# A change to a kernel

A Trainium2 kernel in Tile. Each change is traced through the code before it is run; then its result is given, and at the end why.

## The inputs

From the reference program:

~~~python
kernel_name = 'mk_gnn_preln_d1_gnn_r8_0cdbfd'
_drawn_inputs = setup_inputs
def setup_inputs(seed: int=0):
    np.random.seed(seed)
    _w = jnp.asarray
    def _rec_inputs():
        import jax
        import jax.numpy as jnp
        _gk = jax.random.key(seed)
        x = -0.0008691 + 1 * jax.random.normal(jax.random.fold_in(_gk, 1), (6250, 128), jnp.float32)
        _s = jax.random.randint(jax.random.fold_in(_gk, 2), (100000,), 0, 6250, jnp.int32)
        _d = jax.random.randint(jax.random.fold_in(_gk, 3), (100000,), 0, 6250, jnp.int32)
        _loop = jnp.arange(6250, dtype=jnp.int32)
        src = jnp.concatenate([_s, _d, _loop])
        dst = jnp.concatenate([_d, _s, _loop])
        _o = jnp.argsort(dst, stable=True)
        src = src[_o]
        dst = dst[_o]
        return (x, src, dst)
    x, src, dst = _rec_inputs()
    def _L0_gnn_setup():
        import jax, jax.numpy as jnp
        import numpy as np
        N_NODES = 1250
        N_EDGES = 80000
        IN_CH = 128
        OUT_CH = 128
        key = jax.random.key(seed)
        k1, k2, k3, k4 = jax.random.split(key, 4)
        x = jax.random.normal(k1, (N_NODES, IN_CH), dtype=jnp.float32)
        edge_index = jax.random.randint(k2, (2, N_EDGES), 0, N_NODES, dtype=jnp.int64)
        bound = 1.0 / np.sqrt(2 * IN_CH)
        W = jax.random.uniform(k3, (OUT_CH, 2 * IN_CH), dtype=jnp.float32, minval=-bound, maxval=bound)
        b = jax.random.uniform(k4, (OUT_CH,), dtype=jnp.float32, minval=-bound, maxval=bound)
        return {'x': x, 'W': W, 'b': b, 'edge_index': edge_index}
    _L0_gnn_all = _L0_gnn_setup()
    _L0_gnn_in = {k: v for k, v in _L0_gnn_all.items() if k in ('W', 'b')}
    del _L0_gnn_all
    return {'x': x, 'src': src, 'dst': dst, 'L0_gnn_W': _L0_gnn_in['W'], 'L0_gnn_b': _L0_gnn_in['b']}
def setup_inputs(seed=0):
    import zlib
    import numpy as np
    out = dict(_drawn_inputs(seed))
    spreads = {}
    factors = {}
    for name, (base, spread) in spreads.items():
        noise = np.random.default_rng([zlib.crc32(name.encode()), seed]).standard_normal(out[name].shape)
        drawn = base * np.exp(spread * noise) if base else spread * noise
        out[name] = jnp.asarray(drawn.astype(out[name].dtype))
    for name, factor in factors.items():
        out[name] = (out[name] * factor).astype(out[name].dtype)
    return out
~~~

## The kernel

This version passes the check below. Parts that the changes do not touch are left out, as marked.

~~~python
import math
from contextlib import ExitStack
import concourse.bass as bass
import concourse.tile as tile
from concourse import mybir
from concourse.masks import make_identity
F32 = mybir.dt.float32
BF16 = mybir.dt.bfloat16
I32 = mybir.dt.int32
U32 = mybir.dt.uint32
I16 = mybir.dt.int16
F16 = mybir.dt.float16
F32R = mybir.dt.float32r
AF = mybir.ActivationFunctionType
ALU = mybir.AluOpType
PSUM = bass.MemoryType.PSUM
DRAM = bass.MemoryType.DRAM
P = 128
FMAX = float.fromhex("0x1.fffffep+127")
BMAX = float.fromhex("0x1p+125")
BIG = 1.0e38
EPS = 1e-5
MAGIC = 12582912.0
L = 125
LD = 49
WIN = 1792
REST = 512
LEAST = 256
KL = 440
HEAD = 64
SH = 43
U = 8
GB = 6
LEAD = 16
TL = 10
NEAR = 4
SQ = 25
def divisor_near(n, target, most):
    return min((d for d in range(1, most + 1) if n % d == 0), key=lambda d: abs(d - target))
def gnn_kernel(tc, x, src, dst, W, b, out):
    nc = tc.nc
    N, C = x.shape
    E = src.shape[0]
    Q = N // L
    assert C == P and Q * L == N and Q <= 50 and P * LD >= N and E >= WIN
    SB = divisor_near(E, max(math.isqrt(E), 1 + E // 400), 2048)
    NB = E // SB
    assert NB <= 512
    W2 = WIN
    NBLK = W2 // P
    assert W2 % P == 0
    NS = KL
    NG = NS // U
    assert NS % U == 0
    lo = [b * P * N // E - NEAR for b in range(NBLK)]
    WD = max((b + 1) * P * N // E + NEAR - lo[b] + 1 for b in range(NBLK))
    own = [(max(0, lo[b]), min(LD, lo[b] + WD)) for b in range(NBLK)]
    assert WD % 2 == 1 and all(a < z for a, z in own) and own[0][0] == 0 and own[-1][1] == LD
    assert all(own[b + 1][0] <= own[b][1] for b in range(NBLK - 1)) and 0 < SQ < Q
    KF = 64 + Q
    LASTD = N - (P - 1) * LD
    SPLIT = ((0, L // 16 * 16), (L // 16 * 16, L))
    V = nc.vector
    G_ = nc.gpsimd
    A_ = nc.scalar
    T_ = nc.tensor
    def at(ap, offset, pattern):
        return bass.AP(tensor=ap.tensor, offset=ap.offset + offset, ap=pattern)
    def gather(o, table, idx):
        return G_.indirect_dma_start(out=o, out_offset=None, in_=table,
                                     in_offset=bass.IndirectOffsetOnAxis(ap=idx, axis=0))
    def follow(later, earlier):
        tc.add_manual_dep(later.ins, earlier.ins.name,
                          mybir.DependencyInfo(mybir.DependencyClass.Sync, mybir.DependencyReason.DATA),
                          reason="pace")
    with ExitStack() as ctx:
        const = ctx.enter_context(tc.tile_pool(name="const", bufs=1))
        dram = ctx.enter_context(tc.tile_pool(name="dram", bufs=1, space=DRAM))
        Bt = dram.tile([N, C], F32, name="Bt")
        At = dram.tile([N, C], F32, name="At")
        SelD = dram.tile([KF, Q, L + 1], F16, name="SelD")
        M = dram.tile([P * NS + 1, C], F32, name="M")
        M0 = dram.tile([P * HEAD, C], F32, name="M0")
        rest_list = dram.tile([P * (REST + 8)], I32, name="rest_list")
        M_v = M[:P * NS].rearrange("(p k) c -> p k c", k=NS)
        M0_v = M0.rearrange("(p k) c -> p k c", k=HEAD)
        bad = const.tile([1, 1], I32, name="bad")
        ident = const.tile([P, P], F32, name="ident")
        with ExitStack() as body:
            body.enter_context(tc.manual_schedule())
            keep = body.enter_context(tc.tile_pool(name="keep", bufs=1))
            rows = body.enter_context(tc.tile_pool(name="rows", bufs=GB))
            identb = keep.tile([P, P], BF16, name="identb")
            Bp = keep.tile([L + 1, 2, Q, C], F32R, name="Bp")
            Sel = keep.tile([KF, Q, L + 1], F16, name="Sel")
            TQ = keep.tile([P, NBLK, P], BF16, name="TQ")
            TD = keep.tile([P, NBLK, P], BF16, name="TD")
            TV = keep.tile([P, NBLK, P], BF16, name="TV")
            Vf = [keep.tile([KF, TL * LD], F16, name=f"Vf{i}") for i in range(2)]
            vbias = keep.tile([Q, 3], F32, name="vbias")
            sbias = keep.tile([P, Q], F32, name="sbias")
            dd = keep.tile([P, LD, 1], BF16, name="dd")
            lob = keep.tile([P, NBLK], F32, name="lob")
            far = keep.tile([P, 1], F32, name="far")
            qq = keep.tile([P, Q - SQ, TL], BF16, name="qq")
            jj = keep.tile([P, WD, TL], BF16, name="jj")
            Diff = keep.tile([P, 2, P], F32, name="Diff")
            vs = keep.tile([P, TL // 2 * LD], F32, name="vs")
            ridx = keep.tile([P, NS], I32, name="ridx")
            sdl = keep.tile([P, REST], F32, name="sdl")
            slim = keep.tile([P, NS], F32, name="slim")
            badc = keep.tile([P, 16], F32, name="badc")
            ones = keep.tile([P, P], F32, name="ones")
            ends = keep.tile([P, LD], F32, name="ends")
            last_e = keep.tile([P, LD], I32, name="last_e")
            has = keep.tile([P, LD], F32, name="has")
            rowbase = keep.tile([P, 1], F32, name="rowbase")
            head_i = keep.tile([P, 2], I32, name="head_i")
            head = keep.tile([P, C], F32, name="head")
            tail = keep.tile([P, C], F32, name="tail")
            R48 = keep.tile([P, LD % U, C], F32, name="R48")
# ... lines 122 to 124 left out
            def gather_row():
                k = state["gathered"]
                state["gathered"] = k + 1
                i, j = divmod(k, U)
                if j == 0:
                    Gt[i] = rows.tile([P, U, C], F32, name="G")
                g = gather(Gt[i][:, j], Bt[:, :], ridx[:, k:k + 1])
                if k > LEAD and k % 2 == 0:
                    follow(g, steps[k - LEAD])
            def stream_step():
# ... lines 135 to 139 left out
                G = Gt[i]
# ... lines 141 to 149 left out
            def extract(d):
                g, j = divmod(d, U)
                if j == 0:
                    Rt.append(rows.tile([P, U, C], F32, name="G") if g < LD // U else R48)
                return gather(Rt[g][:, j], M[:, :], last_e[:, d:d + 1])
# ... lines 155 to 158 left out
            def onehots(t):
                if t >= len(tiles):
                    return [], []
                l0, nl = tiles[t]
                h = hots[t % 2]
                if t < 2:
                    oneh[t] = (h.tile([P, NBLK, Q + 1, TL], BF16, name="OHQ"),
                               h.tile([P, NBLK, WD, TL], BF16, name="OHD"))
                    G_.memset(oneh[t][0][:, :, 0], 1.0)
                else:
                    oneh[t] = oneh[t - 2]
                oq, od = oneh[t]
                ls = slice(l0, l0 + nl)
                def each(ap, b0, b1, n):
                    return at(ap, b0 * P + l0, [list(ap.ap[0]), [P, b1 - b0], [0, n], [1, nl]])
                def every(ap, b0, b1, n):
                    return at(ap, 0, [list(ap.ap[0]), [0, b1 - b0], [TL, n], [1, nl]])
                def sgn(a):
                    A_.activation(oq[:, :, a, :nl], TQ[:, :, ls], AF.Sign, scale=2.0, bias=sbias[:, a:a + 1])
                def is_q(b0, b1):
                    V.tensor_tensor(oq[:, b0:b1, SQ + 1:, :nl], each(TQ, b0, b1, Q - SQ), every(qq, b0, b1, Q - SQ),
                                    ALU.is_equal)
                def is_d():
                    V.tensor_tensor(od[:, :, :, :nl], each(TD, 0, NBLK, WD), every(jj, 0, NBLK, WD), ALU.is_equal)
                def val_of():
                    V.tensor_tensor(od[:, :, :, :nl], od[:, :, :, :nl], each(TV, 0, NBLK, WD), ALU.mult)
                def val_last():
                    def all_(ap):
                        return ap.rearrange("p (o b) -> p o b", o=1).to_broadcast([P, LD, NBLK])
                    od_last = oneh["last"] = accp.tile([P, LD, NBLK], BF16, name="od_last")
                    tdl = accp.tile([P, NBLK], BF16, name="tdl")
                    V.tensor_tensor(tdl, TD[:, :, P - 1], lob, ALU.subtract)
                    V.tensor_tensor(od_last, all_(tdl), dd.to_broadcast([P, LD, NBLK]), ALU.is_equal)
                    V.tensor_tensor(od_last, od_last, all_(TV[:, :, P - 1]), ALU.mult)
                half = NBLK // 2
                return [lambda a=a: sgn(a) for a in range(1, SQ + 1)], \
                       [lambda: is_q(0, half), lambda: is_q(half, NBLK), is_d, val_of] + \
                       [val_last] * (t == len(tiles) - 1)
            def products(t, bank):
                if t >= len(tiles):
                    return []
                l0, nl = tiles[t]
                n = cols[t]
                m = n // 2
                st = {}
                f = Vf[t % 2]
                def mat(k, b_, odd):
                    if k == 0 and b_ == 0 and not odd:
                        st["v"] = bank()
                    oq, od = oneh[t]
                    l = 2 * k + odd
                    d0, d1 = own[b_]
                    o = st["v"][64 * odd:64 * odd + Q + 1, k * LD + d0:k * LD + d1]
                    r = at(od, (b_ * WD + d0 - lo[b_]) * TL + l, [list(od.ap[0]), [TL, d1 - d0]])
                    if l0 + l == P - 1:
                        o = st["v"][64 * odd:64 * odd + Q + 1, k * LD:(k + 1) * LD]
                        r = oneh["last"][:, :, b_]
                    T_.matmul(o, oq[:, b_, :, l], r, start=k == 0 and b_ == 0, stop=b_ == NBLK - 1,
                              skip_group_check=True)
                def out_():
                    for r in (0, 64):
                        A_.copy(vs[r:r + Q + 1, :m], st["v"][r:r + Q + 1, :m])
                def diff():
                    for j in range(2):
                        T_.matmul(st["v"][:, j * m:j * m + m], Diff[:, j], vs[:, :m], start=True, stop=True)
                def rows_u():
                    A_.activation(f[:Q, :n], st["v"][:Q, :n], AF.Identity, bias=vbias[:, 0:1])
                def rows_t():
                    A_.activation(st["v"][:Q, :n], st["v"][:Q, :n], AF.Square, bias=vbias[:, 1:2])
                    A_.activation(f[64:64 + Q, :n], st["v"][:Q, :n], AF.Identity, scale=0.5, bias=vbias[:, 2:3])
                return [lambda k=k, b_=b_, o=o: mat(k, b_, o) for k in range(nl // 2) for b_ in range(NBLK)
                        for o in (0, 1)], [out_, diff, rows_u, rows_t]
            with ExitStack() as pre:
                pool = pre.enter_context(tc.tile_pool(name="pre", bufs=1))
                cmp_ = ExitStack()
                hots.append(hotx.enter_context(tc.tile_pool(name="hot0", bufs=1, side="right", reuse_waits="tile")))
                work = cmp_.enter_context(tc.tile_pool(name="work", bufs=3, side="right"))
                qa = pool.tile([P, W2], F32, name="qa")
                kk = pool.tile([P, REST], F32, name="kk")
                q16 = pool.tile([P, W2], BF16, name="q16")
                heads = pool.tile([P, 1], F32, name="heads")
                part0 = pool.tile([P, 2], F32, name="part0")
                w_sb = pool.tile([P, 2 * C], F32, name="w_sb")
                b_sb = pool.tile([1, C], F32, name="b_sb")
                nmr = pool.tile([L, Q], F32, name="nmr")
                bs = pool.tile([1, 2 * P - 1], F32, name="bs")
                lasts_f = sdl[:1, :NB]
                dl = pool.tile([P, WIN], BF16, name="dl")
                ps_d = pre.enter_context(tc.tile_pool(name="ps_d", bufs=1, space=PSUM))
                ps_t = pre.enter_context(tc.tile_pool(name="ps_t", bufs=1, space=PSUM))
                ps_m = pre.enter_context(tc.tile_pool(name="ps_m", bufs=3, space=PSUM))
                dup = ps_d.tile([P, W2], F32, name="dup")
                lasts_i = pool.tile([1, NB], I32, name="lasts_i")
# ... lines 252 to 257 left out
                def load_x(g, engines):
                    n = min(U, Q - g * U)
                    if g not in xg:
                        xg[g] = rows.tile([P, U, C], F32, name="G") if n == U else pool.tile([P, n, C], F32, name="xt")
                    for e, (p0, p1) in zip(engines, SPLIT):
                        e.dma_start(xg[g][p0:p1, :n], x_q[p0:p1, g * U:g * U + n])
# ... lines 264 to 268 left out
                thr = pool.tile([P, 1], F32, name="thr")
                G_.iota(thr, pattern=[[1, 1]], base=0, channel_multiplier=LD, allow_small_or_imprecise_dtypes=True)
                nthr = pool.tile([P, 1], F32, name="nthr")
                G_.iota(nthr, pattern=[[1, 1]], base=1, channel_multiplier=-LD, allow_small_or_imprecise_dtypes=True)
                mid25 = pool.tile([P, 1], F32, name="mid25")
# ... lines 274 to 276 left out
                eps = pool.tile([L, 1], F32, name="eps")
# ... lines 278 to 280 left out
                negid = pool.tile([P, P], F32R, name="negid")
                V.tensor_scalar_mul(negid, ident, -1.0)
                onesb = pool.tile([3, P], BF16, name="onesb")
                V.memset(onesb, 1.0)
                rr = pool.tile([KF, L + 1], F32, name="rr")
                part = pool.tile([KF, 1], F32, name="part")
                on = pool.tile([KF, 2], F32, name="on")
                r64 = pool.tile([KF, L + 1], F32, name="r64")
                cm = pool.tile([KF, L + 1], F16, name="cm")
                G_.iota(rr, pattern=[[1, L + 1]], base=-63, channel_multiplier=0, allow_small_or_imprecise_dtypes=True)
                dg = pool.tile([Q, 2, L + 1], F16, name="dg")
# ... lines 292 to 295 left out
                none = pool.tile([1, 3, C], F32, name="none")
# ... lines 297 to 309 left out
                p = ps_m.tile([P, 512], F32, name="pm")
                T_.matmul(p[:, :NB], ones[:1, :], lasts_f, start=True, stop=True)
                below = pool.tile([P, 1], F32, name="below")
                below_i = pool.tile([P, 1], I32, name="below_i")
                within = pool.tile([P, 1], F32, name="within")
                begin = pool.tile([P, 1], F32, name="begin")
                begin_i = pool.tile([P, 1], I32, name="begin_i")
# ... lines 317 to 320 left out
                dwin = pool.tile([P, WIN], I32, name="dwin")
                swin = pool.tile([P, WIN], I32, name="swin")
                blk = swin[:, :SB]
                gather(blk, dst.rearrange("(b s) -> b s", s=SB), below_i[:, 0:1])
                mids = work.tile([P, W2], BF16, name="mids", bufs=1)
# ... lines 326 to 331 left out
                stats = pool.tile([L, Q, 6], F32, name="stats")
                mv = pool.tile([L, Q, 2], F32, name="mv")
                rstd = pool.tile([L, Q], F32, name="rstd")
                def moments(g):
                    for q in range(g * U, min(g * U + U, Q)):
                        V.bn_stats(stats[:, q], xg[g][:L, q % U])
                def averages(g):
                    for q in range(g * U, min(g * U + U, Q)):
                        V.bn_aggr(mv[:, q], stats[:, q])
                def group(g):
                    return slice(g * U, min(g * U + U, Q))
                def scales_a(g):
                    A_.activation(rstd[:, group(g)], mv[:, group(g), 1], AF.Sqrt, bias=eps)
                def scales_b(g):
                    r = rstd[:, group(g)]
                    V.reciprocal(r, r)
                    V.scalar_tensor_tensor(nmr[:, group(g)], mv[:, group(g), 0], -1.0, r, op0=ALU.mult, op1=ALU.mult)
                w12 = pool.tile([P, C], F32, name="w12")
                V.tensor_sub(w12, w_sb[:, :C], w_sb[:, C:])
                bb = pool.tile([1, 3, C], BF16, name="bb")
                bl = pool.tile([1, C], F32, name="bl")
                b3 = pool.tile([3, 2, C], BF16, name="b3")
# ... lines 354 to 360 left out
                for g in range(3, 7):
                    n = min(U, Q - g * U)
                    xg[g] = rows.tile([P, U, C], F32, name="G") if g < GB else pool.tile([P, n, C], F32, name="xt")
# ... lines 364 to 379 left out
                pb = ps_m.tile([P, 512], F32, name="pm")
                T_.matmul(pb[:1, :P], begin, ident, start=True, stop=True)
                wT = pool.tile([P, 2 * C], F32, name="wT")
                p = ps_m.tile([P, 512], F32, name="pm")
# ... lines 384 to 420 left out
                lower = pool.tile([P, P], F32, name="lower")
# ... lines 422 to 437 left out
                KA = work.tile([P, 64 + W2], I16, name="KA", bufs=1)
                KB = work.tile([P, 64 + W2], I16, name="KB", bufs=1)
                nres = pool.tile([P, 1], F32, name="nres")
                base_i = pool.tile([P, 2], I32, name="base_i")
                def count(e, s):
                    for c0 in range(0, W2, 512):
                        c1 = min(c0 + 512, W2)
                        T_.matmul(dup[:, c0:c1], identb, e[:, c0:c1], start=s == 1, stop=s == SH + 2)
                def shift(s):
                    e = work.tile([P, W2], BF16, name="eq")
                    i1 = KB[:, 65 - s:65 - s + W2] if s % 2 else KA[:, 64 - s:64 - s + W2]
                    V.tensor_tensor(e, KA[:, 64:], i1, ALU.is_equal)
                    count(e, s)
                def deep():
                    s = SH + 1
                    e = work.tile([P, W2], BF16, name="eq")
                    V.memset(e[:, :s], 0.0)
                    V.tensor_tensor(e[:, s:], dl[:, s:], dl[:, :W2 - s], ALU.is_equal)
                    count(e, s)
                def off():
                    e = work.tile([P, W2], BF16, name="eq")
                    V.tensor_scalar(e, mids, far, None, op0=ALU.is_gt)
                    count(e, SH + 2)
                def turned(s, t, b0):
                    g = min(4, NBLK - b0)
                    pt = ps_m.tile([P, 4, P], BF16, name="ptb", tag="pm")
                    for j in range(g):
                        T_.transpose(pt[:, j], s[:, (b0 + j) * P:(b0 + j + 1) * P], identb)
                    if t is TD:
                        for j in range(g):
                            A_.activation(t[:, b0 + j], pt[:, j], AF.Identity, scale=1.0 / 64, bias=lob[:, b0 + j:b0 + j + 1])
                    else:
                        A_.copy(t[:, b0:b0 + g], pt[:, :g])
# ... lines 471 to 474 left out
                def move(i):
                    spans = {9: ((0, REST), (1024, W2 - 512)), 10: ((0, REST),)}.get(i, ((0, W2 - (1 << i)),))
                    for a, z in spans:
                        a1, z1 = a + (1 << i), z + (1 << i)
                        V.tensor_scalar(sh_[:, a:z], pk[:, a1:z1], 1 << (19 + i), None, op0=ALU.bitwise_and)
                        V.copy_predicated(pk[:, a:z], sh_[:, a:z], pk[:, a1:z1])
                def bases():
                    V.tensor_scalar(nres, csum[:, W2 - 1:W2], -1.0, float(W2), op0=ALU.mult, op1=ALU.add)
                    pn = ps_m.tile([P, 512], F32, name="pm")
# ... lines 484 to 493 left out
                def scatter(n):
                    G_.indirect_dma_start(out=rest_list.rearrange("(e o) -> e o", o=1),
                                          out_offset=bass.IndirectOffsetOnAxis(ap=base_i[:, n:n + 1], axis=0),
                                          in_=words[:, n * LEAST:(n + 1) * LEAST], in_offset=None)
                def spread():
                    for n in (1, 0):
                        c = slice(n * LEAST, (n + 1) * LEAST)
                        V.tensor_scalar(words[:, c], pk[:, c], 13, 63, op0=ALU.logical_shift_right, op1=ALU.bitwise_and)
                        V.tensor_tensor(sdl[:, c], words[:, c], kk[:, c], ALU.max)
                        V.tensor_scalar(words[:, c], sdl[:, c], thr, None, op0=ALU.add)
                        V.tensor_scalar(words[:, c], words[:, c], 13, None, op0=ALU.logical_shift_left)
                        V.tensor_scalar(pk[:, c], pk[:, c], 8191, None, op0=ALU.bitwise_and)
                        V.tensor_tensor(words[:, c], words[:, c], pk[:, c], ALU.bitwise_or)
                        scatter(n)
                    nc.sync.dma_start(parts, at(rest_list, 0, [[NS, P], [1, NS + 1]]))
# ... lines 509 to 522 left out
                lw = ln.enter_context(tc.tile_pool(name="lw", bufs=2))
                st = {}
                pts = ps_t.tile([P, 2, 2, P], F32, name="pt")
                def norm(i, j):
                    q = 2 * i + j
                    if j == 0:
                        st["xn", i] = lw.tile([L, 2, C], F32, name="xn")
                        st["pt", i] = pts[:, i % 2]
                    A_.activation(st["xn", i][:, j], xg[q // U][:L, q % U], AF.Identity, scale=rstd[:, q:q + 1],
                                  bias=nmr[:, q:q + 1])
                def turn(i):
                    for j in range(2):
                        T_.transpose(st["pt", i][:, j, :L], st["xn", i][:, j], ident[:L, :L])
                def relu(i):
                    st["hT", i] = lw.tile([P, 2, P], F32, name="hT")
                    A_.activation(st["hT", i][:, :, :L], st["pt", i][:, :, :L], AF.Relu)
                def weigh(i, j):
                    if j == 0:
                        st["pm", i] = ps_m.tile([P, 2, 2 * C], F32, name="pm")
                    pm = st["pm", i]
                    T_.matmul(pm[:L, j], st["hT", i][:, j, :L], wT, start=j == 0, stop=False, skip_group_check=True)
                    if j == 1:
                        T_.matmul(pm[:L, :, C:], onesb[:, :L], b3, start=False, stop=False, skip_group_check=True)
                def keep_all(i):
                    if i % 2 == 0:
                        st["ba", i // 2] = lw.tile([L, 4, 2 * C], F32, name="ba", bufs=2)
                    A_.copy(st["ba", i // 2][:, i % 2 * 2:i % 2 * 2 + 2], st["pm", i][:L])
                def piece(i, e):
                    A_.copy(Bp[:L, e, 2 * i:2 * i + 2], st["pm", i][:L, :, :C])
                def less(i, e):
                    T_.matmul(st["pm", i][:L, :, :C], negid[:L, :L], Bp[:L, e, 2 * i:2 * i + 2], start=False,
                              stop=True, skip_group_check=True)
                def store(i):
                    if i % 2 or i == NH - 1:
                        q0, q1 = i // 2 * 4, 2 * i + 2
                        for o, c in ((Bt_q, 0), (At_q, C)):
                            for p0, p1 in SPLIT:
                                nc.sync.dma_start(o[p0:p1, q0:q1], st["ba", i // 2][p0:p1, :q1 - q0, c:c + C])
                NH = Q // 2
                made = {"ln": 0}
                def step():
                    i = made["ln"]
                    made["ln"] = i + 1
                    def on(d):
                        return 0 <= i - d < NH
                    if on(5):
                        piece(i - 5, 1)
                    if on(4):
                        piece(i - 4, 0)
                        keep_all(i - 4)
                        store(i - 4)
                    if on(2):
                        relu(i - 2)
                    if on(0):
                        norm(i, 0)
                        norm(i, 1)
                    if on(1):
                        turn(i - 1)
                    if on(3):
                        weigh(i - 3, 0)
                        weigh(i - 3, 1)
                    if on(4):
                        less(i - 4, 0)
                STEPS = NH + 5
                for _ in range(6):
                    step()
                A_.activation(dlf, dwin, AF.Relu, bias=nthr)
                V.tensor_scalar(qa, swin, -62.0, 0.008, op0=ALU.add, op1=ALU.mult)
                V.tensor_scalar_add(qa, qa, MAGIC)
                V.tensor_scalar_add(q16, qa, -MAGIC)
                V.tensor_scalar(dl, dlf, float(LD + 2), 64.0, op0=ALU.min, op1=ALU.mult)
                for g in (4, 5, 6):
                    V.memset(xg[g][:L, 0, 0:1], 0.0)
                    load_x(g, (nc.sync, nc.sync))
                V.memset(KA[:, :64], -1.0)
                V.memset(KB[:, :64], -1.0)
                V.tensor_tensor(KA[:, 64:], dl, q16, ALU.add)
                V.tensor_copy(KB[:, 64:], KA[:, 63:63 + W2])
                scales_b(3)
                signs, vals = onehots(0)
                early = [(s, t, b0) for s, t in ((q16, TQ), (dl, TD)) for b0 in range(0, NBLK, 4)]
                tests = [lambda s=s: shift(s) for s in range(1, SH + 1)] + [deep, off]
                V.tensor_tensor(mids, dl, mids, ALU.subtract)
                for n, f in enumerate(tests):
                    f()
                    if n == 6:
                        A_.activation(mids, mids, AF.Square)
                    if n % 14 == 8:
                        step()
                    elif n % 5 == 2 and early:
                        turned(*early.pop(0))
                    if n >= 20 and n % 5 == 0:
                        for g in signs[n - 20:n - 15]:
                            g()
                    if n in (12, 24, 36):
                        moments(3 + n // 12)
                        averages(3 + n // 12)
                        scales_a(3 + n // 12)
                    if n in (14, 26, 38):
                        scales_b(3 + n // 12)
                assert not early
                for g in signs[25:]:
                    g()
                cmp_.close()
                late = pre.enter_context(tc.tile_pool(name="late", bufs=1, side="right", reuse_waits="tile"))
                first = late.tile([P, W2], BF16, name="first")
                res = late.tile([P, W2], BF16, name="res")
                val = late.tile([P, W2], BF16, name="val")
                csum = late.tile([P, W2], F16, name="csum")
                A_.activation(val, dl, AF.Square, scale=1.0 / 64, bias=mid25)
                V.tensor_scalar(first, val, (LD / 2) ** 2, None, op0=ALU.is_le)
                V.scalar_tensor_tensor(res, dup, 0.0, first, op0=ALU.is_gt, op1=ALU.mult)
                V.tensor_scalar(val, res, -1.0, 1.0, op0=ALU.mult, op1=ALU.add)
                V.tensor_tensor_scan(csum, val, val, 0.0, op0=ALU.add, op1=ALU.max)
                for _ in range(3):
                    step()
                bases()
                V.scalar_tensor_tensor(pk, dl, 128.0, swin, op0=ALU.mult, op1=ALU.add)
                V.scalar_tensor_tensor(sh_, csum, float(1 << 19), res, op0=ALU.mult, op1=ALU.mult)
                V.tensor_tensor(pk, pk, sh_, ALU.bitwise_or)
# ... lines 643 to 648 left out
                V.tensor_tensor(first, first, res, ALU.subtract)
                V.scalar_tensor_tensor(dlf, q16, float(-L), swin, op0=ALU.mult, op1=ALU.add)
                V.scalar_tensor_tensor(val, dlf, float(-L), first, op0=ALU.add, op1=ALU.mult)
                for b0 in range(0, NBLK, 4):
                    turned(val, TV, b0)
                for f in vals[:3]:
                    f()
                V.tensor_scalar(ridx, parts[:, 1:], 8191, None, op0=ALU.bitwise_and)
                vals[3]()
                bank0 = ps_m.tile([P, 512], F32, name="pm")
                mats, rest = products(0, lambda: bank0)
                for f in mats + rest:
                    f()
                parted()
                V.scalar_tensor_tensor(q16[:, 1:], dl[:, 1:], 1.0, dl[:, :WIN - 1], op0=ALU.mult, op1=ALU.is_lt,
                                       accum_out=badc[:, 0:1])
                V.scalar_tensor_tensor(q16[:, 1:], dl[:, 1:], -64.0, dl[:, :WIN - 1], op0=ALU.add, op1=ALU.is_gt,
                                       accum_out=badc[:, 2:3])
                V.tensor_tensor(bs[:, P:], bs[:, 1:P], bs[:, :P - 1], ALU.subtract)
                V.tensor_scalar(q16[:1, :P - 1], bs[:, P:], float(WIN), None, op0=ALU.is_ge, op1=ALU.add,
                                accum_out=badc[:1, 3:4])
                V.tensor_scalar(badc[:1, 4:5], bs[:, P - 1:P], float(E - WIN), None, op0=ALU.is_lt)
                V.tensor_scalar(badc[:1, 6:7], bs[:, 0:1], 0.0, None, op0=ALU.is_gt)
                for c, t, n, v in ((5, nmr, Q, float.fromhex("0x1p10")), (7, w_sb, 2 * C, float.fromhex("0x1p90")), (9, b_sb, C, float.fromhex("0x1p90"))):
                    o = badc[:t.shape[0], c:c + 1]
                    o2 = badc[:t.shape[0], c + 6:c + 7]
                    V.tensor_scalar(q16[:t.shape[0], :n], t, v, None, op0=ALU.is_le, op1=ALU.add, accum_out=o)
                    V.tensor_scalar(q16[:t.shape[0], :n], t, -v, None, op0=ALU.is_ge, op1=ALU.add, accum_out=o2)
                    for a in (o, o2):
                        V.tensor_scalar(a, a, -1.0, float(n), op0=ALU.mult, op1=ALU.add)
                while state["gathered"] < LEAD:
                    gather_row()
            with ExitStack() as main:
                accp = main.enter_context(tc.tile_pool(name="accp", bufs=1, reuse_waits="tile"))
                acc = accp.tile([P, P * LD], F32, name="acc")
                hots.append(hotx.enter_context(tc.tile_pool(name="hot1", bufs=1, side="right", reuse_waits="tile")))
                mid = ExitStack()
                ohp = mid.enter_context(tc.tile_pool(name="ohp", bufs=3, reuse_waits="tile"))
                two = mid.enter_context(tc.tile_pool(name="two", bufs=2, reuse_waits="tile"))
                ps_z = mid.enter_context(tc.tile_pool(name="ps_z", bufs=3, space=PSUM, reuse_waits="tile"))
                ps_s = mid.enter_context(tc.tile_pool(name="ps_s", bufs=2, space=PSUM, reuse_waits="tile"))
                ps_v = mid.enter_context(tc.tile_pool(name="ps_v", bufs=1, space=PSUM, reuse_waits="tile"))
                pairs = [(t, i) for t in range(len(tiles)) for i in range(0, Q, 2)]
                NP_ = Q // 2
                def z_and_onehot(t, i):
                    n = cols[t]
                    oh = ohp.tile([L + 1, 2, 512], F32R, name="oh")
                    for j in range(2):
                        z = ps_z.tile([L + 1, 512], F32, name="z")
                        T_.matmul(z[:, :n], Sel[:, i + j], Vf[t % 2][:, :n], start=True, stop=True)
                        A_.activation(oh[:, j, :n], z[:, :n], AF.Relu)
                    return oh
                def some(fs, left):
                    for f in fs[:math.ceil(len(fs) / max(left, 1))]:
                        fs.pop(0)()
                def last_rows():
                    st = {}
                    n8 = math.ceil(LD / 8) * 8
                    def flags():
                        st["v"] = two.tile([P, REST + n8], F32, name="found", bufs=1)
                        st["i"] = two.tile([P, n8], U32, name="where", bufs=1)
                        G_.iota(st["v"][:, REST:], pattern=[[1, n8]], base=1, channel_multiplier=0,
                                allow_small_or_imprecise_dtypes=True)
                        V.tensor_tensor(st["v"][:, :REST - 1], sdl[:, :REST - 1], sdl[:, 1:], ALU.not_equal)
                        V.tensor_copy(st["v"][:, REST - 1:REST], sdl[:, REST - 1:])
                    def flagged():
                        V.tensor_tensor(st["v"][:, :REST - 1], st["v"][:, :REST - 1], sdl[:, :REST - 1], ALU.mult)
                    def find(a):
                        V.max_index(st["i"][:, a:a + 8], st["v"][:, REST + a:REST + a + 8], st["v"])
                    def rows_of_m():
                        V.tensor_copy(ends, st["i"][:, :LD])
                        V.tensor_scalar(has, ends, float(REST), None, op0=ALU.is_lt)
                        V.tensor_scalar(ends, ends, rowbase, float(-P * NS), op0=ALU.add, op1=ALU.add)
                        V.scalar_tensor_tensor(has, ends, 0.0, has, op0=ALU.min, op1=ALU.mult)
                        V.tensor_scalar_add(last_e, has, float(P * NS))
                    return [flags, flagged] + [lambda a=a: find(a) for a in range(0, n8, 8)] + [rows_of_m]
                def add_x():
                    for p0, p1, g, n in ((0, P - 16, LD, 4), (P - 16, P - 1, LD, 4), (P - 1, P, LASTD, 2)):
                        m = g * C // n
                        assert m * n == g * C and m <= 2048
                        G_.dma_start(at(xa, 0, [[xa.ap[0][0], P], [m, n], [1, m]])[p0:p1],
                                     at(x, p0 * LD * C, [[LD * C, p1 - p0], [m, n], [1, m]]), accum_op=ALU.add, max_dma_last_dim=4 * m)
                oh = z_and_onehot(*pairs[0])
                soon, hot_fs = list(onehots(1)), [[], []]
                mats, rest = [], []
                def due(k):
                    return min(NS, int(1.6 * min(k, NP_) + 1.45 * max(k - NP_, 0)))
                xa = None
                acc2 = None
                fixed, extracted, headed = 0, 0, False
                lasts = last_rows()
                for k, (t, i) in enumerate(pairs):
                    n = cols[t]
                    left = NP_ - i // 2
                    if i == 0:
                        acc2 = two.tile([P, 2, 512], F32, name="acc2")
                        if t == len(tiles) - 1:
                            hotx.close()
                            fin = main.enter_context(tc.tile_pool(name="fin", bufs=3, side="right",
                                                                  reuse_waits="tile"))
                            xa = fin.tile([P, LD, C], F32, name="xa", bufs=1)
                            for p0, p1, d0, g in ((0, P - 16, 0, LD), (P - 16, P - 1, 0, LD), (P - 1, P, 0, LASTD)):
                                nc.sync.dma_start(xa[p0:p1, d0:d0 + g], at(At, p0 * LD * C, [[LD * C, p1 - p0], [1, g * C]]))
                            nc.sync.dma_start(xa[P - 1:P, LASTD:], at(At, 0, [[LD * C, 1], [1, (LD - LASTD) * C]]))
                        new_products = products(t + 1, lambda: ps_v.tile([P, 512], F32, name="pv"))
                        mats, rest = new_products or ([], [])
                        if t:
                            hot_fs = list(onehots(t + 2))
                    if t == 0 and i == 20:
                        hot_fs = list(onehots(2))
                    if (t or not (soon[0] or soon[1])) and i // 2 % 2 == 0:
                        some(mats, (left - 8) / 2)
                    nxt = z_and_onehot(*pairs[k + 1]) if k + 1 < len(pairs) else None
                    for f in rest[:1 if not mats and rest else 0]:
                        rest.pop(0)()
                    ps = ps_s.tile([P, 2, 512], F32, name="ps")
                    for j in range(2):
                        for e in range(2):
                            T_.matmul(ps[:, j, :n], Bp[:, e, i + j], oh[:, j, :n], start=e == 0, stop=e == 1)
                    if i == 0:
                        maxed = V.tensor_copy(acc2[:, :, :n], ps[:, :, :n])
                    else:
                        maxed = V.tensor_tensor(acc2[:, :, :n], acc2[:, :, :n], ps[:, :, :n], ALU.max)
                    while state["ran"] < due(k + 1):
                        stream_step()
                        if state["gathered"] < NS:
                            gather_row()
                    if state["ran"] >= HEAD + 2 * U and not headed:
                        gather(head, M0[:, :], head_i[:, 1:2])
                        headed = True
                    if state["ran"] == NS and not fixed:
                        nc.sync.dma_start(tail[1:], state["prev"][:P - 1])
                        fixed = k
                    elif fixed and k == fixed + 2:
                        V.scalar_tensor_tensor(head, tail, slim[:, 0:1], head, op0=ALU.min, op1=ALU.max)
                        G_.indirect_dma_start(out=M[:, :],
                                              out_offset=bass.IndirectOffsetOnAxis(ap=head_i[:, 0:1], axis=0),
                                              in_=head, in_offset=None)
                    elif fixed and k > fixed + 2 and k % 2:
                        for d in range(extracted, min(extracted + 4, LD)):
                            g = extract(d)
                            if d == extracted:
                                follow(g, maxed)
                        extracted = min(extracted + 4, LD)
                    if xa is not None and i == 30:
                        add_x()
                    some(soon[0], 10 - i // 2)
                    some(soon[1], 8 - i // 2)
                    some(hot_fs[0], left - 5)
# ... lines 798 to 800 left out
                    if i == Q - 2:
                        c0 = tiles[t][0] * LD
                        V.tensor_tensor(acc[:, c0:c0 + n].rearrange("p (k two d) -> p two k d", two=2, d=LD),
                                        *(acc2[:, j, :n].rearrange("p (two k d) -> p two k d", two=2, d=LD)
                                          for j in range(2)), ALU.max)
                    if k % 6 == 0 and k > 2 * NP_ and lasts:
                        lasts.pop(0)()
                assert state["ran"] == NS and fixed + 2 < len(pairs)
                for d in range(extracted, LD):
                    extract(d)
                mid.close()
                ps_f = main.enter_context(tc.tile_pool(name="ps_f", bufs=4, space=PSUM, reuse_waits="tile"))
                p = ps_f.tile([P, 4, P], F32, name="pf")
                T_.matmul(p[:1, 0, :16], ones[:, :1], badc, start=True, stop=True)
                acc_v = acc.rearrange("c (p d) -> c d p", d=LD)
                for d0 in range(0, LD, U):
                    g = min(U, LD - d0)
                    o = fin.tile([P, U, C], F32, name="o", bufs=3)
                    for j0 in range(0, g, 4):
                        j1 = min(j0 + 4, g)
                        pf = ps_f.tile([P, 4, P], F32, name="pf")
                        for j in range(j0, j1):
                            T_.transpose(pf[:, j - j0], acc_v[:, d0 + j], ident)
                        V.tensor_tensor(o[:, j0:j1], Rt[d0 // U][:, j0:j1], pf[:, :j1 - j0], ALU.max)
                    if d0 == 0:
                        bsum = fin.tile([1, 1], F32, name="bsum", bufs=1)
                        V.tensor_reduce(bsum, p[:1, 0, :16], axis=mybir.AxisListType.X, op=ALU.add)
                        V.tensor_copy(bad, bsum)
                    V.tensor_add(o[:, :g], o[:, :g], xa[:, d0:d0 + g])
                    if d0 + g <= LASTD:
                        parts = ((0, P, g),)
                    else:
                        parts = ((0, P - 16, g), (P - 16, P - 1, g), (P - 1, P, LASTD - d0))
                    for e, (p0, p1, n) in zip((nc.sync, A_, A_), parts):
                        if n > 0:
                            e.dma_start(at(out, (p0 * LD + d0) * C, [[LD * C, p1 - p0], [1, n * C]]), o[p0:p1, :n])
        EB = divisor_near(E, P, P)
        beyond = nc.values_load(bad[0:1, 0:1], min_val=0, max_val=1 << 24)
        with tc.If(beyond > 0):
            with tc.tile_pool(name="any", bufs=1) as pool, tc.tile_pool(name="any2", bufs=2) as work, \
                    tc.tile_pool(name="ps_a", bufs=2, space=PSUM) as ps_a:
                BT = pool.tile([P, N], F32, name="BT")
                best = pool.tile([P, N], F32, name="best")
                V.memset(best, -FMAX)
                for n in range(Q):
                    t = work.tile([L, C], F32, name="t")
                    nc.sync.dma_start(t, Bt[n * L:(n + 1) * L, :])
                    p = ps_a.tile([P, P], F32, name="pa")
                    T_.transpose(p[:, :L], t, ident[:L, :L])
                    V.tensor_copy(BT[:, n * L:(n + 1) * L], p[:, :L])
                sd = pool.tile([1, 2, EB], I32, name="sd")
# ... lines 852 to 859 left out
                for n in range(Q):
                    R = work.tile([L, C], F32, name="R")
                    a = work.tile([L, C], F32, name="a")
                    xo = work.tile([L, C], F32, name="xo")
                    none = work.tile([L, C], F32, name="none")
                    mask = work.tile([L, C], I32, name="mask")
                    nc.sync.dma_start(a, At[n * L:(n + 1) * L, :])
                    nc.sync.dma_start(xo, x[n * L:(n + 1) * L, :])
                    p = ps_a.tile([P, P], F32, name="pa")
# ... lines 869 to 875 left out
_INS = ["x", "src", "dst", "L0_gnn_W", "L0_gnn_b"]
def kernel(**inputs):
# ... lines 878 to 882 left out
    for name in _INS:
        a = np.ascontiguousarray(inputs[name])
        arrays[f"in_{name}"] = a
        args.append(nc.dram_tensor(f"in_{name}", a.shape, mybir.dt.from_np(a.dtype), kind="ExternalInput").ap())
    args.append(nc.dram_tensor("out_x", inputs["x"].shape, F32, kind="ExternalOutput").ap())
# ... lines 888 to 892 left out
~~~

## The check

Each version is built for the chip and then run in the instruction-level simulator with its race detector on. The run must end, and the outputs must be finite and agree with the reference within bounds. A version can fail by a data race, a semaphore race, a deadlock, NaN or inf, wrong values, a read of memory that it has not written, or a refusal by the build. The simulator fills memory that was never written with NaN and refuses most reads of bytes that still belong to an earlier tile. Tile gives a tile its slot at its first write; tiles of one tag take their slots in the order in which the code first writes them, while other ready work may be reordered; a deadlock over slots is found when the kernel is built.

## Change 1, to the kernel above

~~~diff
--- before.py
+++ after.py
@@ -34,7 +34,7 @@
 LEAD = 16
 TL = 10
 NEAR = 4
-SQ = 25
+SQ = 37
 def divisor_near(n, target, most):
     return min((d for d in range(1, most + 1) if n % d == 0), key=lambda d: abs(d - target))
 def gnn_kernel(tc, x, src, dst, W, b, out):
@@ -190,9 +190,8 @@
                     V.tensor_tensor(tdl, TD[:, :, P - 1], lob, ALU.subtract)
                     V.tensor_tensor(od_last, all_(tdl), dd.to_broadcast([P, LD, NBLK]), ALU.is_equal)
                     V.tensor_tensor(od_last, od_last, all_(TV[:, :, P - 1]), ALU.mult)
-                half = NBLK // 2
                 return [lambda a=a: sgn(a) for a in range(1, SQ + 1)], \
-                       [lambda: is_q(0, half), lambda: is_q(half, NBLK), is_d, val_of] + \
+                       [lambda: is_q(0, NBLK), is_d, val_of] + \
                        [val_last] * (t == len(tiles) - 1)
             def products(t, bank):
                 if t >= len(tiles):
@@ -576,17 +575,17 @@
                     if on(0):
                         norm(i, 0)
                         norm(i, 1)
-                    if on(1):
-                        turn(i - 1)
                     if on(3):
                         weigh(i - 3, 0)
                         weigh(i - 3, 1)
                     if on(4):
                         less(i - 4, 0)
+                    if on(1):
+                        turn(i - 1)
                 STEPS = NH + 5
                 for _ in range(6):
                     step()
-                A_.activation(dlf, dwin, AF.Relu, bias=nthr)
+                V.tensor_scalar(dlf, dwin, nthr, 0.0, op0=ALU.add, op1=ALU.max)
                 V.tensor_scalar(qa, swin, -62.0, 0.008, op0=ALU.add, op1=ALU.mult)
                 V.tensor_scalar_add(qa, qa, MAGIC)
                 V.tensor_scalar_add(q16, qa, -MAGIC)
@@ -621,7 +620,7 @@
                     if n in (14, 26, 38):
                         scales_b(3 + n // 12)
                 assert not early
-                for g in signs[25:]:
+                for g in signs[30:]:
                     g()
                 cmp_.close()
                 late = pre.enter_context(tc.tile_pool(name="late", bufs=1, side="right", reuse_waits="tile"))
@@ -651,10 +650,10 @@
                 V.scalar_tensor_tensor(val, dlf, float(-L), first, op0=ALU.add, op1=ALU.mult)
                 for b0 in range(0, NBLK, 4):
                     turned(val, TV, b0)
-                for f in vals[:3]:
+                for f in vals[:2]:
                     f()
                 V.tensor_scalar(ridx, parts[:, 1:], 8191, None, op0=ALU.bitwise_and)
-                vals[3]()
+                vals[2]()
                 bank0 = ps_m.tile([P, 512], F32, name="pm")
                 mats, rest = products(0, lambda: bank0)
                 for f in mats + rest:
@@ -722,17 +721,29 @@
                         V.scalar_tensor_tensor(has, ends, 0.0, has, op0=ALU.min, op1=ALU.mult)
                         V.tensor_scalar_add(last_e, has, float(P * NS))
                     return [flags, flagged] + [lambda a=a: find(a) for a in range(0, n8, 8)] + [rows_of_m]
-                def add_x():
-                    for p0, p1, g, n in ((0, P - 16, LD, 4), (P - 16, P - 1, LD, 4), (P - 1, P, LASTD, 2)):
-                        m = g * C // n
-                        assert m * n == g * C and m <= 2048
-                        G_.dma_start(at(xa, 0, [[xa.ap[0][0], P], [m, n], [1, m]])[p0:p1],
-                                     at(x, p0 * LD * C, [[LD * C, p1 - p0], [m, n], [1, m]]), accum_op=ALU.add, max_dma_last_dim=4 * m)
+                def load_some():
+                    d0 = adds[-1][1] if adds else 0
+                    d1 = min(d0 + XG, LD)
+                    xo = fin.tile([P, XG, C], F32, name="xo", bufs=2)
+                    for o, ap in ((xa[:, d0:d1], At), (xo[:, :d1 - d0], x)):
+                        for p0, p1, g in ((0, P - 16, d1), (P - 16, P - 1, d1), (P - 1, P, min(d1, LASTD))):
+                            if g > d0:
+                                nc.sync.dma_start(o[p0:p1, :g - d0],
+                                                  at(ap, (p0 * LD + d0) * C, [[LD * C, p1 - p0], [1, (g - d0) * C]]))
+                        g = max(d0, LASTD)
+                        if d1 > g:
+                            nc.sync.dma_start(o[P - 1:P, g - d0:], at(ap, 0, [[LD * C, 1], [1, (d1 - g) * C]]))
+                    adds.append((d0, d1, xo))
+                def add_some(n):
+                    d0, d1, xo = adds[n]
+                    V.tensor_add(xa[:, d0:d1], xa[:, d0:d1], xo[:, :d1 - d0])
                 oh = z_and_onehot(*pairs[0])
                 soon, hot_fs = list(onehots(1)), [[], []]
                 mats, rest = [], []
                 def due(k):
                     return min(NS, int(1.6 * min(k, NP_) + 1.45 * max(k - NP_, 0)))
+                XG = 13
+                adds = []
                 xa = None
                 acc2 = None
                 fixed, extracted, headed = 0, 0, False
@@ -747,9 +758,6 @@
                             fin = main.enter_context(tc.tile_pool(name="fin", bufs=3, side="right",
                                                                   reuse_waits="tile"))
                             xa = fin.tile([P, LD, C], F32, name="xa", bufs=1)
-                            for p0, p1, d0, g in ((0, P - 16, 0, LD), (P - 16, P - 1, 0, LD), (P - 1, P, 0, LASTD)):
-                                nc.sync.dma_start(xa[p0:p1, d0:d0 + g], at(At, p0 * LD * C, [[LD * C, p1 - p0], [1, g * C]]))
-                            nc.sync.dma_start(xa[P - 1:P, LASTD:], at(At, 0, [[LD * C, 1], [1, (LD - LASTD) * C]]))
                         new_products = products(t + 1, lambda: ps_v.tile([P, 512], F32, name="pv"))
                         mats, rest = new_products or ([], [])
                         if t:
@@ -790,8 +798,10 @@
                             if d == extracted:
                                 follow(g, maxed)
                         extracted = min(extracted + 4, LD)
-                    if xa is not None and i == 30:
-                        add_x()
+                    if fixed and k - fixed in (11, 15):
+                        add_some((k - fixed) // 4 - 2)
+                    if fixed and k - fixed in (3, 7, 11, 15):
+                        load_some()
                     some(soon[0], 10 - i // 2)
                     some(soon[1], 8 - i // 2)
                     some(hot_fs[0], left - 5)
@@ -805,7 +815,7 @@
                                           for j in range(2)), ALU.max)
                     if k % 6 == 0 and k > 2 * NP_ and lasts:
                         lasts.pop(0)()
-                assert state["ran"] == NS and fixed + 2 < len(pairs)
+                assert state["ran"] == NS and tiles[-1][0] == pairs[fixed][0] * TL and adds[-1][1] == LD
                 for d in range(extracted, LD):
                     extract(d)
                 mid.close()
@@ -815,7 +825,9 @@
                 acc_v = acc.rearrange("c (p d) -> c d p", d=LD)
                 for d0 in range(0, LD, U):
                     g = min(U, LD - d0)
-                    o = fin.tile([P, U, C], F32, name="o", bufs=3)
+                    if d0 in (16, 32):
+                        add_some(1 + d0 // 16)
+                    o = fin.tile([P, U, C], F32, name="o", bufs=2)
                     for j0 in range(0, g, 4):
                         j1 = min(j0 + 4, g)
                         pf = ps_f.tile([P, 4, P], F32, name="pf")
~~~

### Trace

1. The diff, in order.
 - `SQ` 25→37: sizes `qq`, the range of `sgn`, the rows of `is_q`.
 - `onehots`: `half` goes and one `is_q(0, NBLK)` remains; the second list loses one entry.
 - `step()`: `turn(i - 1)` moves below `weigh` and `less`; touches `pts`.
 - `dlf` is now made by a VectorE `tensor_scalar`.
 - `signs[25:]`→`signs[30:]`.
 - `vals[:3]`, `vals[3]`→`vals[:2]`, `vals[2]`.
 - `add_x` becomes `load_some`/`add_some`, with new tag `xo` (2 slots) in `fin`; the up-front `xa` loads go.
 - The loop calls, the assertion, `add_some` in the final loop, and `o` from 3 slots to 2.

2. Shapes after `SQ`. N=6250, so Q=50; W2=1792, so NBLK=14; P=128 and TL=10 give 13 tiles. Row 0 of `oq` is the memset to 1.0, rows 1..37 come from `sgn`, rows 38..50 from `oq[:, b0:b1, SQ + 1:, :nl]`, which is 13 rows, equal to `Q - SQ` and to the extent of `qq`. All 51 rows have a nominal writer. The fills of `qq`, `sbias` and `Diff` are in lines not printed.

3. The tile-0 sign schedule. `signs, vals = onehots(0)` gives 37 sign closures. Question: is each one called? `tests` has 43 shifts plus `deep` and `off`, 45 entries, so n runs 0..44. The unchanged line is `for g in signs[n - 20:n - 15]` under `n >= 20 and n % 5 == 0`. Trips:
 - n=20: signs[0:5], a=1..5.
 - n=25: signs[5:10], a=6..10.
 - n=30: signs[10:15], a=11..15.
 - n=35: signs[15:20], a=16..20.
 - n=40: signs[20:25], a=21..25.
 - n=45 does not occur.
 Then `for g in signs[30:]` runs indices 30..36, a=31..37. Indices 25..29, a=26..30, are called by neither loop. The old tail started at 25, exactly where the trips stop. No other printed line uses `signs`.

4. Does anything else write rows 26..30 of tile 0? The memset covers row 0 only, and `is_q` starts at row 38. For t=0 the tile is fresh from `h.tile(...)`, in the `hot0` pool, entered on the right side ahead of `work`. `oneh[2] = oneh[0]` writes them only later, for tile 2, from `hot_fs` at t=0, i=20, after `products(0, ...)` has been issued in the preamble. Those bytes are therefore unwritten when tile 0 uses them.

5. Who reads them? `mats, rest = products(0, lambda: bank0)` followed by `for f in mats + rest: f()` issues every `T_.matmul(o, oq[:, b_, :, l], r, ...)`. The stationary operand spans all 51 rows, so the first matmul, with b_=0 and l=0, reads rows 26..30. Each row is a stationary column, hence an output partition: `st["v"][26:31]` takes the unwritten contents. `out_` copies them into `vs[r:r + Q + 1]`, and `diff` contracts over the partitions of `vs`, so even a zero entry in `Diff` times NaN spreads it. The first illegal event is the matmul's read.

6. The `vals` reindexing. For t=0 the second list is [is_q, is_d, val_of]; `val_last` is added only for t=12. `vals[:2]` runs is_q and is_d, then `vals[2]()` runs val_of, which multiplies `od` after is_d wrote it. `TV` is turned just above. Consistent.

7. `turn` moved. Within a step, `relu(i-2)` reads `pts[:, (i-2)%2]`, while `turn(i-1)` writes the other half; the two halves share one 2 KiB bank (2·2·128·4 bytes). TensorE against ScalarE on a bank would be a collision, as the Trainium skill's PSUM page states, but the language orders same-bank accesses of two engines within a tensor. `weigh(i-3)` needs `hT` made one step before, and `less(i-4)` needs `piece(i-4)`, earlier in the same step. The transposes do not accumulate, so clearing bits in the bank harms nothing.

8. `dlf` on VectorE: `(dwin + nthr) max 0` equals Relu with that bias. `nthr` is a [P,1] fp32 pointer scalar, legal beside an int32 stream converted to fp32, and node values below 6250 stay exact. Its readers follow in program order.

9. The `xa` reload. `due(k+1)` reaches 440 when 40+1.45·m ≥ 440, m=276, k+1=301, so `fixed`=300, which is pair (12, 0); `tiles[12][0]`=120 matches `12 * TL`. `load_some` at k=303, 307, 311, 315 covers 0–13, 13–26, 26–39, 39–49, ending at LD=49; 325 pairs exist. `fin` and `xa` are opened at k=300, before the first load.
 LASTD=27: chunk 2 loads one row for partition 127 and fills the other 12 from row 0; chunk 3 fills all 10 from row 0. No byte of a chunk is left out.

10. `xo` slots. Chunk 2 takes chunk 0's slot at k=311, after `add_some(0)` (11//4−2=0) on the same trip; chunk 3 follows `add_some(1)` at k=315. `add_some(2)` comes at d0=16, before the d0=24 block first needs row 26; `add_some(3)` at d0=32 precedes row 39. No slot cycle, and loads against adds are ordered by the tile dependencies.

11. Space late in the kernel, in bytes per partition: printed `keep` about 88,000, `rows` 24,576, `accp` 26,488, `ohp` 12,288, `two` 10,688, and `fin` 25,088+13,312+8,192+4=46,596. The sum is about 208,700 plus `const` at 516. Against about 212,800, some 3.6 KB remains; padding and left-out tiles could eat into that, yet no printed line exceeds the limit.

12. Later tiles take the whole first list through `soon[0]` and `hot_fs[0]`. With 37 entries `some(hot_fs[0], left - 5)` starts at ceil(37/20)=2 and empties by left=6. Only tile 0 is affected by the slice.

13. Left-out bodies (`bases`, `parted`, `stream_step`, `kernel`) are not guessed at; the missed closures depend on printed lines alone. The gap at a=26..30 holds on every schedule, because the writers are never issued, whereas tight space is only a possibility. The forecast is a read of never-written SBUF by tile 0's matmuls; if that read itself were tolerated, NaN would follow from it.

Verdict before the run: it reads memory that it has not written, or goes out of bounds (chance of passing: 3 in 100).

### Result

The version read memory that it had not written, or went out of bounds.

~~~text
RuntimeError: Attempt to read data for sbuf tensor OHQ_495 (id: 101) accessed memory that's partially uninitialized
~~~

## Trying a fix

Steps 3 to 5 found this fault: the message's `OHQ_495` carries the name of the `OHQ` tile that `onehots(0)` makes, partially unwritten at a=26..30. The repair must issue `signs[25]` to `signs[29]`; starting the tail at 25, where the trips stop, does so and keeps `SQ = 37`.

~~~diff
--- before.py
+++ after.py
@@ -621,5 +621,5 @@
                         scales_b(3 + n // 12)
                 assert not early
-                for g in signs[30:]:
+                for g in signs[25:]:
                     g()
                 cmp_.close()
~~~

The five trips issue indices 0..24 and the tail now issues 25..36, so all 37 sign rows of tile 0 are written before `products(0, ...)` reads them. No tile is added, and the build already accepted the space and the assertions. The remaining risk is a fault later in the run that the first one hid, such as in the `xa` and `xo` loads or in left-out users of `SQ`; the trace found none, so a pass is likely. Chance of passing: 90 in 100.

The patched version passed the check.

The run confirms that with the tail at 25 every sign row of tile 0 has a writer in time; the patched version was not run on a chip. The patch cures the fault and adds no order between engines. It gives up one line of the change, the shorter tail, so 12 sign activations follow the tests instead of 7. The other place to mend is the trips' own slice, which could issue more closures among the tests.

## Why change 1 failed

The rule comes from the code: each row that a plain matmul reads needs a writer that is issued before it, so slices that share out a list of such writers must leave no entry out. Before the change the trips stopped exactly where the tail began, and that protected tile 0's rows. On a chip the five missing sign rows would hold leftover bytes in the product, so harm follows from the code; this was not run.

The trace in hindsight. Step 3 decided it, and steps 4 and 5 follow the rows to the matmul. The message does not name the reader; that matmul is the likely one.

Step 12 is false for tile 2: "starts at ceil(37/20)=2". That list is set at t=0, i=20, where `left` is 15, so it starts at ceil(37/10)=4; it still empties by `left` = 6.

The space doubt of step 11 is settled for the build: the failing version reached the simulator, and the patched version keeps the same `fin` tiles. The pass also shows the reload, the moved `turn` and the VectorE `dlf` together clear of this check; none was tested alone, and it settles nothing about the chip. The finding on rows 26..30 rests on printed lines; the 13 tiles of step 2 and `tiles[12][0]`=120 of step 9 are inferred, since the lines that define `tiles` are left out.

To carry over. When a change lengthens a list of closures that fixed slices issue in pieces, recount every slice against the new length and confirm that each closure is called before the instruction that reads its rows.
